# A change to a kernel

A Trainium2 kernel in raw Bass. Each change is traced through the code before it is run; then its result is given, and at the end why.

## The inputs

The reference program's inputs, by name, type and shape:

~~~text
x: float32 [4, 512, 512]
fside_BxS2xS2_0: float32 [4, 512, 512]
ctx_1024: float32 [4, 512, 256]
L0_attn_w_qa: float32 [512, 384]
L0_attn_q_norm_w: float32 [384]
L0_attn_w_qb: float32 [384, 3072]
L0_attn_w_kva: float32 [512, 192]
L0_attn_kv_norm_w: float32 [128]
L0_attn_w_kvb: float32 [128, 4096]
L0_attn_w_o: float32 [2048, 512]
L0_ffn_router_w: float32 [8, 512]
L0_ffn_w1: float32 [8, 512, 128]
L0_ffn_w2: float32 [8, 128, 512]
L0_ffn_w3: float32 [8, 512, 128]
~~~

## The kernel

This version passes the check below. Parts that the changes do not touch are left out, as marked.

~~~python
import concourse.bass as bass
from concourse import mybir
from contextlib import ExitStack
import math
B, L, D = 4, 512, 512
P = 128
TB = L // P
NT = B * TB
DC = D // P
H, DN, DR, DV = 16, 128, 64, 128
QL, KVL = 384, 128
QC = QL // P
AW = QL + KVL + DR
NPAIR = B * H // 2
GH = 8
E, FF = 8, 128
INNER = 256
PSCALE = 4096.0
ROUND = 12582912.0
QMAX = 127.0
def decoder_layer(nc, x, fside, ctxw, w_qa, q_norm_w, w_qb, w_kva, kv_norm_w, w_kvb, w_o,
                  router_w, w1, w2, w3, rope_tab, out):
    fp32, fp16, bf16, u32 = mybir.dt.float32, mybir.dt.float16, mybir.dt.bfloat16, mybir.dt.uint32
    ALU, ACT, AX = mybir.AluOpType, mybir.ActivationFunctionType, mybir.AxisListType
    RMAX = bass.bass_isa.ReduceOp.max
    es = ExitStack()
    def sem(name):
        return es.enter_context(nc.semaphore(name))
    def at(t, off, n):
        return t[:, off:off + n] if isinstance(off, int) else t[:, bass.ds(off, n)]
    x1_dram = nc.dram_tensor("x_after_attention", (B, L, D), fp32, kind="Internal").ap()
    with es:
        ident16 = es.enter_context(nc.sbuf_tensor("ident16", [P, P], fp16))
        identb = es.enter_context(nc.sbuf_tensor("identb", [P, P], bf16))
        identf = es.enter_context(nc.sbuf_tensor("identf", [P, P], fp32))
        maskb = es.enter_context(nc.sbuf_tensor("maskb", [P, P], bf16))
        scal = es.enter_context(nc.sbuf_tensor("scal", [P, 40], fp32))
        banks = [es.enter_context(nc.psum_tensor(f"bank{i}", [P, 512], fp32)) for i in range(8)]
        half = scal[:, 0:4]
        phalf = scal[:, 4:8]
# ... lines 41 to 50 left out
        ARENA = 52200
        arena = es.enter_context(nc.sbuf_tensor("arena", [P, ARENA], fp32))
        place = [0]
        def take(cols, dt=fp32):
            words = cols if dt in (fp32, u32) else (cols + 1) // 2
            a = arena[:, place[0]:place[0] + words]
            place[0] += words
            assert place[0] <= ARENA, place
            return a if dt == fp32 else a.bitcast(dt)
# ... lines 60 to 65 stand in the diff
        CT = take(2 * 2 * (QC + 1) * L, fp16)
# ... lines 67 to 72 stand in the diff
        QR = take(2 * 3 * L, fp16)
        RT1, RT2 = take(TB * 2 * DR), take(TB * 2 * DR)
        RH = take(TB * 2 * 2 * DR, fp16)
        RL = take(TB * 2 * DR, fp16)
        PF = take(2 * L)
        PH = take(2 * 2 * L, fp16)
        PT = take(2 * 2 * TB * L, fp16)
# ... lines 80 to 89 left out
        NEGM, NB, SUM, RC = (small[:, 2 * k:2 * k + 2] for k in range(4))
# ... lines 91 to 97 left out
        place[0] = fixed
# ... lines 99 to 108 left out
        place[0] = end_attn
        const_made = sem("const_made")
        tab_in = sem("tab_in")
        wa_in, wb_in, wk_in, wo_in, nw_in = (sem(n) for n in ("wa_in", "wb_in", "wk_in", "wo_in", "nw_in"))
        normed = sem("normed")
        amax_done, amax_all, units = sem("amax_done"), sem("amax_all"), sem("units")
        wa_hi, wa_lo = sem("wa_hi"), sem("wa_lo")
        hw_hi, hw_lo = sem("hw_hi"), sem("hw_lo")
        hw_t, hw_teb, hw_tek = sem("hw_t"), sem("hw_teb"), sem("hw_tek")
        hw_q, hw_o = sem("hw_q"), sem("hw_o")
        hw_qh, hw_ql, hw_oh, hw_ol = sem("hw_qh"), sem("hw_ql"), sem("hw_oh"), sem("hw_ol")
        dve_set = sem("dve_set")
        xt_in, ln_stat, ln_agg, ln_var, ln_rstd, xn_made, xn_hi, xn_lo = (
            sem(n) for n in ("xt_in", "ln_stat", "ln_agg", "ln_var", "ln_rstd", "xn_made", "xn_hi", "xn_lo"))
        xn_t, xn_te, qa_mm, kv_mm, sq_done, sv_made, srq_made = (
            sem(n) for n in ("xn_t", "xn_te", "qa_mm", "kv_mm", "sq_done", "sv_made", "srq_made"))
        cf_made, ch_hi, ch_lo, kr_own, kr_made, cn_made, ct_t, kr_t, ct_te, kr_te = (
            sem(n) for n in ("cf_made", "ch_hi", "ch_lo", "kr_own", "kr_made", "cn_made", "ct_t", "kr_t", "ct_te", "kr_te"))
        srq_pow = sem("srq_pow")
        s_mm, s_max, s_bias, s_exp, s_rc, s_hi, s_lo, pt_t, pt_te = (
            sem(n) for n in ("s_mm", "s_max", "s_bias", "s_exp", "s_rc", "s_hi", "s_lo", "pt_t", "pt_te"))
        s_r4 = sem("s_r4")
        pv_mm, o_hi, o_lo, qn_mm, qn_hi, qn_lo = (sem(n) for n in ("pv_mm", "o_hi", "o_lo", "qn_mm", "qn_hi", "qn_lo"))
        r_mm, r_rot, r_sum, r_hi, r_split, r_th, r_tl, r_teh, r_tel = (
            sem(n) for n in ("r_mm", "r_rot", "r_sum", "r_hi", "r_split", "r_th", "r_tl", "r_teh", "r_tel"))
        y_mm, y_added, xa_in, xa_out = sem("y_mm"), sem("y_added"), sem("xa_in"), sem("xa_out")
        TRI = ((0, 0), (0, 1), (1, 0))
        S_BANKS, T_BANK, O_BANK, Y_BANK, Q_BANK, R_BANK, P_BANK = (0, 1), 2, 3, 4, 5, 6, 7
        bank16 = [b_[:, :].bitcast(fp16) for b_ in banks]
        bankb = [b_[:, :].bitcast(bf16) for b_ in banks]
# ... lines 139 to 162 left out
        def qn(h, hl, tok, n):
            return QN[:, (h * 2 + hl) * L + tok:(h * 2 + hl) * L + tok + n]
        def qr(par, kind, tok, n):
            return QR[:, (par * 3 + kind) * L + tok:(par * 3 + kind) * L + tok + n]
        def pt(hp, hl, kt, q, n):
            o = ((hp * 2 + hl) * TB + kt) * L + q
            return PT[:, o:o + n]
        def walk(eng, pair):
# ... lines 171 to 176 left out
            with eng.Fori(3, 12) as d:
# ... lines 178 to 180 left out
            with eng.Fori(12, 15) as d:
                for j in range(2):
                    pair(d * 2 + j, j)
            for j in range(2):
                pair(30 + j, j, last=(j == 1))
        PROJECT = {(0, 6): (4, range(0, 4)), (1, 0): (5, range(4, 6)), (1, 3): (5, range(6, 8)),
                   (1, 5): (4, range(0, 1)), (1, 6): (4, range(1, 5)), (0, 0): (5, range(5, 8))}
# ... lines 188 to 238 stand in the diff
            sem(n) for n in ("m_stat", "m_agg", "m_var", "m_rstd", "m_norm", "m_t", "m_t32", "m_tb"))
        m_sc, m_own, m_dz, m_ez, m_w = (sem(n) for n in ("m_sc", "m_own", "m_dz", "m_ez", "m_w"))
# ... lines 241 to 298 stand in the diff
            last.then_inc(late_const, 1)
            with pool.Fori(0, NT) as n:
                pool.wait_ge(m_var, n + 1)
                pool.tensor_tensor(mrs, meps, half[:, 0:1], ALU.pow).then_inc(m_rstd, 1)
                pool.wait_ge(m_dz, n + 1)
# ... lines 304 to 328 stand in the diff
            def silus(n):
                act.wait_ge(m_x, n + 1)
                for k in range(2):
                    last = act.activation(MSG[:, k * 512:(k + 1) * 512], banks[2 + k][:, :], ACT.Silu)
                last.then_inc(m_silu, 1)
            def evac(n):
                act.wait_ge(m_ht, n + 1)
                act.activation(MHT, bankb[6], ACT.Copy).then_inc(m_hte, 1)
# ... lines 337 to 339 left out
            with act.Fori(1, NT - 1) as n:
# ... lines 341 to 343 left out
            silus(NT - 1)
            evac(NT - 2)
            evac(NT - 1)
        def later_dve(dve):
            def chain(sem_, turn, per):
                k = [0]
                def link(ins):
                    k[0] += 1
                    assert k[0] <= per
# ... lines 353 to 433 stand in the diff
                dve.wait_ge(m_stat, n + 1)
                dve.memset(mcar, 0.0)
                dve.bn_aggr(mmv, m6).then_inc(m_agg, 1)
                dve.wait_ge(m_agg, n + 1)
                dve.tensor_scalar(meps, mmv[:, 1:2], 1e-5, None, ALU.add).then_inc(m_var, 1)
                dve.wait_ge(m_rstd, n + 1)
                if not (isinstance(n, int) and n == 0):
                    dve.wait_ge(m_t, n)
                dve.tensor_scalar(MXT, xall(n), mmv[:, 0:1], mrs, ALU.subtract, ALU.mult).then_inc(m_norm, 1)
            def cast(n):
                dve.wait_ge(m_t32, n + 1)
                if not (isinstance(n, int) and n == 0):
                    dve.wait_ge(m_x, n)
                dve.tensor_copy(XTB, XT32).then_inc(m_tb, 1)
            def route(n):
                link = chain(m_own, n, 7)
                dve.wait_ge(m_sc, n + 1)
                link(dve.tensor_copy(SCO, banks[1][:, 0:E]))
                dve.memset(mcar2, 0.0)
                link(dve.max(MX, SCO))
                dve.tensor_tensor(DZ, MX[:, 1:2], MX[:, 0:1], ALU.subtract).then_inc(m_dz, 1)
                link(dve.max_index(IX, MX, SCO))
                link(dve.tensor_copy(IXF, IX))
# ... lines 457 to 463 left out
                dve.tensor_tensor(WV, WV, WV2, ALU.add).then_inc(m_w, 1)
# ... lines 465 to 475 left out
            def add_out(n):
                dve.wait_ge(m_y, n + 1)
                dve.tensor_tensor(xall(n), banks[7][:, :], xall(n), ALU.add).then_inc(m_out, 1)
            dve.wait_ge(late_const, 2)
            dve.wait_ge(rt_t, 1)
            dve.tensor_copy(RT, banks[7][:, 0:DC * E]).then_inc(rt_made, 1)
# ... lines 482 to 488 left out
            with dve.Fori(1, NT - 1) as n:
                norm(n + 1)
                gate(n)
                add_out(n - 1)
                cast(n + 1)
                route(n + 1)
            gate(NT - 1)
# ... lines 496 to 545 stand in the diff
                last = pe.transpose(banks[7][:, q * E:(q + 1) * E], RWN[0:E, q * P:(q + 1) * P], identf[0:E, 0:E])
            last.then_inc(rt_t, 1)
            pe.wait_ge(rt_made, 1)
            pe.wait_ge(w_cast, 3)
            def front(n):
                pe.wait_ge(m_norm, n + 1)
                if not (isinstance(n, int) and n == 0):
                    pe.wait_ge(m_t32, n)
                for q in range(DC):
                    last = pe.transpose(banks[0][:, q * P:(q + 1) * P], MXT[:, q * P:(q + 1) * P], identf[:, :])
                last.then_inc(m_t, 1)
            def router(n):
                pe.wait_ge(m_t32, n + 1)
                for q in range(DC):
                    last = pe.matmul(banks[1][:, 0:E], XT32[:, q * P:(q + 1) * P], RT[:, q * E:(q + 1) * E],
                                     start=(q == 0), stop=(q == DC - 1))
                last.then_inc(m_sc, 1)
            def up(n):
                pe.wait_ge(m_tb, n + 1)
                if not (isinstance(n, int) and n == 0):
                    pe.wait_ge(m_h, n)
                for w, bank in ((W1B, 2), (W3B, 4)):
# ... lines 568 to 604 left out
        def _(sp):
# ... lines 606 to 609 left out
            sp.dma_start(qnw, q_norm_w.rearrange("(c p) -> p c", p=P), allow_slow_non_contiguous=True).then_inc(nw_in, 16)
            sp.dma_start(knw, kv_norm_w.rearrange("(c p) -> p c", p=P), allow_slow_non_contiguous=True).then_inc(nw_in, 16)
            sp.dma_start(SK, w_kvb).then_inc(wk_in, 16)
# ... lines 613 to 616 left out
            sp.dma_start(ROPE, rope_tab).then_inc(tab_in, 16)
            def load_xt(n):
                if isinstance(n, int) and n == 0:
                    sp.wait_ge(hw_lo, H)
                    sp.wait_ge(hw_hi, H)
                    sp.wait_ge(hw_ql, H)
                    sp.wait_ge(hw_ol, H)
                    sp.wait_ge(wa_lo, 1)
                    sp.wait_ge(hw_o, H)
                else:
                    sp.wait_ge(xn_made, n)
                xf = x.rearrange("b l n -> (b l) n")
                src = xf[n * P:(n + 1) * P, :] if isinstance(n, int) else xf[bass.ds(n * P, P), :]
                sp.dma_start(XT, src).then_inc(xt_in, 16)
            def load_xa(b):
                src = x[b] if isinstance(b, int) else x[bass.ds(b, 1)].rearrange("a l n -> (a l) n")
                sp.dma_start(XA.rearrange("p (t n) -> p t n", t=TB),
                             src.rearrange("(t p) n -> p t n", p=P)).then_inc(xa_in, 16)
            def store_xa(b):
                sp.wait_ge(y_added, 8 * b + 8)
                dst = x1_dram[b] if isinstance(b, int) else x1_dram[bass.ds(b, 1)].rearrange("a l n -> (a l) n")
                sp.dma_start(dst.rearrange("(t p) n -> p t n", p=P),
                             XA.rearrange("p (t n) -> p t n", t=TB)).then_inc(xa_out, 16)
                sp.wait_ge(xa_out, 16 * b + 16)
            load_xt(0)
            load_xa(0)
            with sp.Fori(1, TB) as n:
                load_xt(n)
            for d in range(4):
                load_xt(TB + d)
            with sp.Fori(1, 3) as b:
                load_xt(4 * b + 4)
                load_xt(4 * b + 5)
                load_xt(4 * b + 6)
                store_xa(b - 1)
                load_xa(b)
# ... lines 653 to 659 stand in the diff
            pool.memset(half, -0.5).then_inc(const_made, 1)
            pool.memset(phalf, 0.5).then_inc(const_made, 1)
            pool.memset(eone, math.e).then_inc(const_made, 1)
            for t, fill in ((ident16, 1.0), (identb, 1.0), (identf, 1.0)):
                pool.memset(t[:, :], 0.0).then_inc(const_made, 1)
            pool.memset(maskb[:, :], 0.0).then_inc(const_made, 1)
            pool.wait_ge(const_made, 7)
            for t in (ident16, identb, identf):
# ... lines 668 to 673 left out
            def prep_rstd(n):
                pool.wait_ge(ln_var, n + 1)
                pool.tensor_tensor(rstd, veps, half[:, 0:1], ALU.pow).then_inc(ln_rstd, 1)
            def prep_norm(n):
                pool.wait_ge(sv_made, n + 1)
                pool.tensor_tensor(srq, sv, half[:, 0:2], ALU.pow).then_inc(srq_pow, 1)
            def bias(G, g):
# ... lines 681 to 683 left out
            def rope_sum(i):
                pool.wait_ge(r_rot, i + 1)
                pool.tensor_tensor(RT1, RT1, RT2, ALU.add).then_inc(r_sum, 1)
# ... lines 687 to 718 left out
        def _(act):
            act.preload_act_table_set("exp_and_others")
            act.wait_ge(units, 1)
            act.activation(WA[:, 0:DC * AW], SA, ACT.Copy, scale=ainv[:, 0:1]).then_inc(wa_hi, 1)
            def split_head(h, hp):
# ... lines 724 to 728 left out
                src = B3[:, :, h:h + 1, :] if isinstance(h, int) else B3[:, :, bass.ds(h, 1), :]
                src = src.rearrange("p c a n -> p c (a n)")
# ... lines 731 to 733 left out
                dst = R3[:, :, h * DR:(h + 1) * DR] if isinstance(h, int) else R3[:, :, bass.ds(h * DR, DR)]
# ... lines 735 to 740 left out
            def head_products(h):
                act.wait_ge(hw_t, 2 * h + 2)
                act.activation(HKT, bank16[1][:, 0:512], ACT.Copy).then_inc(hw_tek, 1)
                act.wait_ge(hw_q, h + 1)
                q3 = WQ[:, 0:QC * H * DN].rearrange("p (c n) -> p c n", c=QC)
                act.activation(q3[:, :, bass.ds(h * DN, DN)], banks[2][:, 0:384].rearrange("p (c n) -> p c n", c=QC),
                               ACT.Copy).then_inc(hw_qh, 1)
                act.wait_ge(hw_o, h + 1)
                act.activation(at(WO, h * D, D), banks[3][:, :], ACT.Copy).then_inc(hw_oh, 1)
# ... lines 750 to 758 left out
            def prep_hi(n):
# ... lines 760 to 762 left out
                act.activation(XH[:, 0:D], XN, ACT.Copy).then_inc(xn_hi, 1)
            def prep_te(n):
                act.wait_ge(xn_t, n + 1)
                act.activation(XNT, bank16[P_BANK][:, :], ACT.Copy).then_inc(xn_te, 1)
# ... lines 767 to 779 left out
            def prep_cn(n, par, tile):
                act.wait_ge(ch_lo, n + 1)
                act.activation(part_cn(par, tile), CH.rearrange("p (l c) -> p l c", l=2)[:, :, QL:QL + KVL],
                               ACT.Copy).then_inc(cn_made, 1)
            def exps(G, g):
# ... lines 785 to 789 left out
                act.activation(PF[:, (g % 2) * L:(g % 2) * L + n], banks[S_BANKS[g % 2]][:, 0:n], ACT.Exp,
                               bias=NB[:, g % 2:g % 2 + 1], scale=sc_exp,
                               accum_out=SUM[:, g % 2:g % 2 + 1]).then_inc(s_exp, 1)
            def pt_evac(i, g):
# ... lines 794 to 798 left out
                dst = PT[:, hp * 4096:(hp + 1) * 4096].rearrange("p (l k q) -> p l k q", l=2, k=TB)
                src = bank16[T_BANK].rearrange("p (l k q) -> p l k q", l=2, k=TB)
                act.activation(dst[:, :, 0:k + 1, k * P:(k + 1) * P], src[:, :, 0:k + 1, :],
                               ACT.Copy).then_inc(pt_te, 1)
            def out_hi(Hd, gpar, slot):
                act.wait_ge(pv_mm, Hd + 1)
                act.activation(ot(gpar, 0, slot, 0, L), banks[O_BANK][:, :], ACT.Copy).then_inc(o_hi, 1)
            def qn_hi_(Hd, h):
                act.wait_ge(qn_mm, Hd + 1)
                act.activation(qn(h, 0, 0, L), banks[Q_BANK][:, :], ACT.Copy).then_inc(qn_hi, 1)
            def rope_hi(i):
# ... lines 810 to 814 left out
                act.activation(v[:, :, 0, :], RT1.rearrange("p (a d) -> p a d", d=DR), ACT.Copy).then_inc(r_hi, 1)
            def pair(i, j, first=False, last=False, prep=None):
                G = 8 * i
# ... lines 818 to 862 left out
        def _(dve):
# ... lines 864 to 883 left out
            dve.tensor_reduce(amax[:, 4:5], SO, AX.X, ALU.max, apply_absolute_value=True).then_inc(amax_done, 1)
# ... lines 885 to 897 left out
            dve.scalar_tensor_tensor(out=WA[:, DC * AW:2 * DC * AW], in0=SA, scalar=ainv[:, 0:1],
                                     in1=WA[:, 0:DC * AW], op0=ALU.mult, op1=ALU.subtract).then_inc(wa_lo, 1)
            def split_head(h, hp):
                dve.wait_ge(hw_hi, h + 1)
                B3 = SB.rearrange("p (c h n) -> p c h n", c=QC, h=H)
                src = B3[:, :, h:h + 1, :] if isinstance(h, int) else B3[:, :, bass.ds(h, 1), :]
                src = src.rearrange("p c a n -> p c (a n)")
# ... lines 905 to 918 left out
                dve.scalar_tensor_tensor(out=HO[:, o + D:o + 2 * D], in0=at(SO, h * D, D), scalar=ainv[:, 4:5],
                                         in1=HO[:, o:o + D], op0=ALU.mult, op1=ALU.subtract).then_inc(hw_lo, 1)
# ... lines 921 to 1049 left out
            def pair(i, j, first=False, last=False, prep=None):
                G = 8 * i
# ... lines 1052 to 1114 left out
        def _(pe):
# ... lines 1116 to 1347 left out
def kernel(**inputs):
# ... lines 1349 to 1354 left out
    for name in _INS + ['rope_table']:
        a = rope_table() if name == 'rope_table' else _np.ascontiguousarray(inputs[name])
        arrays[f"in_{name}"] = a
        args.append(nc.dram_tensor(f"in_{name}", a.shape, _mybir.dt.from_np(a.dtype), kind="ExternalInput").ap())
    args.append(nc.dram_tensor("out_0", (B, L, D), _mybir.dt.float32, kind="ExternalOutput").ap())
# ... lines 1360 to 1362 left out
~~~

## The check

Each version is built for the chip and then run in the instruction-level simulator with its race detector on. The run must end, and the outputs must be finite and agree with the reference within bounds. A version can fail by a data race, a semaphore race, a deadlock, NaN or inf, wrong values, a read of memory that it has not written, or a refusal by the build. The simulator fills memory that was never written with NaN and refuses most reads of bytes that still belong to an earlier tile.

## Change 1, to the kernel above

~~~diff
--- before.py
+++ after.py
@@ -60,6 +60,7 @@
         WA = take(2 * DC * AW, fp16)
         WQ = take(2 * QC * H * DN, fp16)
         WR = take(2 * QC * H * DR, fp16)
+        early_free = place[0]
         WO = take(2 * H * D, fp16)
         ROPE = take(2 * TB * 2 * DR)
         fixed = place[0]
@@ -67,6 +68,7 @@
         CN = take(2 * 2 * TB * KVL, fp16)
         KR = take(2 * 3 * L, fp16)
         OT = take(2 * 2 * GH * L, fp16)
+        XA_AT = place[0]
         XA = take(TB * D)
         XT = take(D)
         QN = take(2 * 2 * L, fp16)
@@ -188,51 +190,60 @@
         ADD = {(1, 4): 5, (0, 1): 5}
         def started(q):
             return not (isinstance(q, int) and q < 0)
+        XALL_AT = XA_AT - (B - 1) * TB * D
+        XALL = arena[:, XALL_AT:XALL_AT + NT * D]
         place[0] = 0
-        XALL = take(NT * D)
-        W1S, W3S = take(E * D), take(E * D)
+        WF = [take(TB * D) for _ in range(2)]
+        WC = [take(TB * INNER) for _ in range(2)]
+        W1S = take(E * D)
+        assert place[0] <= early_free
+        W3S = take(E * D)
         W1B, W3B, W2B = (take(E * D, bf16) for _ in range(3))
+        moe = place[0]
+        NX = [take(TB * D) for _ in range(2)]
+        HF = [take(TB * D) for _ in range(2)]
+        WSB = [take(D) for _ in range(1)]
+        ones = take(P)
+        assert place[0] <= XALL_AT
+        place[0] = XALL_AT + NT * D
+        SG = [take(TB * INNER) for _ in range(2)]
+        AG = [take(TB * INNER) for _ in range(2)]
+        QX = [take(TB * D, bf16) for _ in range(2)]
+        QXT = [take(DC * L, bf16) for _ in range(2)]
+        QWT = [take(DC * L, bf16) for _ in range(2)]
+        DIAG = [take(2 * D) for _ in range(2)]
+        WSB.append(take(D))
+        RWN = take(D)
         RT = take(DC * E)
-        moe = place[0]
-        WF = take(TB * D)
-        WC = take(TB * INNER)
-        NX = take(TB * D)
-        XS = take(TB * D)
-        HF = take(TB * D)
-        SG = take(TB * INNER)
-        AG = take(TB * INNER)
-        QX = take(TB * D, bf16)
-        QXT, QWT = take(DC * L, bf16), take(DC * L, bf16)
-        DIAG = take(2 * D)
-        WSB = take(D)
-        ones = take(P)
-        sm = take(80)
-        AMT = sm[:, 0:32]
-        AM = sm[:, 32:40]
-        SS, RS = sm[:, 40:44], sm[:, 44:48]
-        XM, WM = sm[:, 48:52], sm[:, 52:56]
-        IV = sm[:, 56:60]
-        q6, qmv, qcar, qeps, qrs = sm[:, 60:66], sm[:, 66:68], sm[:, 68:69], sm[:, 69:70], sm[:, 70:71]
+        sm = [take(92) for _ in range(2)]
+        AMT = [t[:, 0:32] for t in sm]
+        AM = [t[:, 32:40] for t in sm]
+        SS, RS = [t[:, 40:44] for t in sm], [t[:, 44:48] for t in sm]
+        XM, WM = [t[:, 48:52] for t in sm], [t[:, 52:56] for t in sm]
+        IV = [t[:, 56:60] for t in sm]
+        q6, qmv, qcar = sm[0][:, 60:84], sm[1][:, 60:68], sm[1][:, 68:69]
+        qeps, qrs = sm[1][:, 70:74], sm[1][:, 74:78]
         place[0] = moe
         MXT = take(D)
         XT32, XTB = take(D), take(D, bf16)
         MSG = take(E * FF)
         MH = take(E * FF, bf16)
         MHT = take(E * FF, bf16)
-        RWN = take(D)
         ms = take(100)
         m6, mmv, mcar, meps, mrs = ms[:, 0:6], ms[:, 6:8], ms[:, 8:9], ms[:, 9:10], ms[:, 10:11]
         SCO, MX, IXF, IOTA, WV, WV2 = (ms[:, 16 + 8 * k:24 + 8 * k] for k in range(6))
         IX = ms[:, 64:72].bitcast(u32)
         DZ, EZ, DEN, P1, P2, mcar2 = (ms[:, 72 + k:73 + k] for k in range(6))
-        (xall_in, wf_in, wc_in, w13_in, w2_in, rw_in, w_cast) = (
-            sem(n) for n in ("xall_in", "wf_in", "wc_in", "w13_in", "w2_in", "rw_in", "w_cast"))
+        (wf_in, wc_in, w1_in, w3_in, w2_in, rw_in, w_cast) = (
+            sem(n) for n in ("wf_in", "wc_in", "w1_in", "w3_in", "w2_in", "rw_in", "w_cast"))
+        x_in = [sem(f"x_in{b}") for b in range(B - 1)]
         late_const = sem("late_const")
         q_stat, q_agg, q_var, q_rstd, q_norm = (sem(n) for n in ("q_stat", "q_agg", "q_var", "q_rstd", "q_norm"))
         c_t, c_max, c_own, c_pow, c_diag, c_bc = (sem(n) for n in ("c_t", "c_max", "c_own", "c_pow", "c_diag", "c_bc"))
         x_q, x_t, x_te, w_q, w_t, w_te = (sem(n) for n in ("x_q", "x_t", "x_te", "w_q", "w_t", "w_te"))
         qx_r, qw_r, v_diag, v_bc, v_own, l_mm, l_out = (
             sem(n) for n in ("qx_r", "qw_r", "v_diag", "v_bc", "v_own", "l_mm", "l_out"))
+        w_row = sem("w_row")
         act_s, act_m, wsb_made, x2_made = sem("act_s"), sem("act_m"), sem("wsb_made"), sem("x2_made")
         rt_t, rt_made = sem("rt_t"), sem("rt_made")
         m_stat, m_agg, m_var, m_rstd, m_norm, m_t, m_t32, m_tb = (
@@ -241,58 +252,63 @@
         m_x, m_silu, m_h, m_ht, m_hte, m_y, m_out, y_out = (
             sem(n) for n in ("m_x", "m_silu", "m_h", "m_ht", "m_hte", "m_y", "m_out", "y_out"))
         LIN = ((D, 0), (INNER, 1))
+        def batch_of(r, u):
+            return (r * 2 + (u + B - 1)) & (B - 1)
+        def layer_of(r, l, u):
+            return r * 4 + (l * 2 + u)
         def xall(n):
             return at(XALL, n * D, D)
         def later_sync(sp):
-            sp.wait_ge(xa_out, 16 * B)
-            sp.dma_start(XALL.rearrange("p (b t n) -> p b t n", b=B, t=TB),
-                         x1_dram.rearrange("b (t p) n -> p b t n", p=P)).then_inc(xall_in, 16)
-            def load_weights(b):
-                for l, (w, s, done) in enumerate(((fside, WF, wf_in), (ctxw, WC, wc_in))):
-                    if isinstance(b, int):
-                        src = w[b]
-                    else:
-                        src = w[bass.ds(b, 1)].rearrange("a l n -> (a l) n")
-                        sp.wait_ge(w_q, (b * 2 + l - 2) * TB + TB)
-                    sp.dma_start(s.rearrange("p (t n) -> p t n", t=TB),
-                                 src.rearrange("(t p) n -> p t n", p=P)).then_inc(done, 16)
-            load_weights(0)
-            for w, s in ((w1, W1S), (w3, W3S)):
-                for c in range(DC):
-                    sp.dma_start(s.rearrange("p (c e f) -> p c e f", c=DC, e=E)[:, c],
-                                 w[:, c * P:(c + 1) * P, :].rearrange("e p f -> p e f")).then_inc(w13_in, 16)
+            def load_weights(u, l, b, after=None):
+                w, s, done = ((fside, WF, wf_in), (ctxw, WC, wc_in))[l]
+                if after is not None:
+                    sp.wait_ge(w_q, after * TB + TB)
+                    sp.wait_ge(done, 32)
+                sp.dma_start(s[u].rearrange("p (t n) -> p t n", t=TB),
+                             w[b].rearrange("(t p) n -> p t n", p=P)).then_inc(done, 16)
+            sp.wait_ge(qn_mm, 2 * NPAIR)
+            for l in range(2):
+                for u in range(2):
+                    load_weights(u, l, batch_of(0, u))
+            for c in range(DC):
+                sp.dma_start(W1S.rearrange("p (c e f) -> p c e f", c=DC, e=E)[:, c],
+                             w1[:, c * P:(c + 1) * P, :].rearrange("e p f -> p e f")).then_inc(w1_in, 16)
+            sp.wait_ge(y_added, NPAIR)
+            for b in range(B - 1):
+                sp.dma_start(at(XALL, b * TB * D, TB * D).rearrange("p (t n) -> p t n", t=TB),
+                             x1_dram[b].rearrange("(t p) n -> p t n", p=P)).then_inc(x_in[b], 16)
+            sp.dma_start(RWN[0:E, :], router_w).then_inc(rw_in, 16)
+            for c in range(DC):
+                sp.dma_start(W3S.rearrange("p (c e f) -> p c e f", c=DC, e=E)[:, c],
+                             w3[:, c * P:(c + 1) * P, :].rearrange("e p f -> p e f")).then_inc(w3_in, 16)
             sp.wait_ge(w_cast, 1)
             sp.dma_start(W1S.rearrange("p (e n) -> p e n", e=E), w2.rearrange("e p n -> p e n")).then_inc(w2_in, 16)
-            with sp.Fori(1, B) as b:
-                load_weights(b)
-            sp.wait_ge(l_out, B * 2 * TB)
-            sp.wait_ge(qx_r, B * 2 * TB)
-            sp.dma_start(RWN[0:E, :], router_w).then_inc(rw_in, 16)
+            for l in range(2):
+                for u in range(2):
+                    load_weights(u, l, batch_of(1, u), layer_of(0, l, u))
             with sp.Fori(0, NT) as n:
                 sp.wait_ge(m_out, n + 1)
                 sp.dma_start(out.rearrange("b l n -> (b l) n")[bass.ds(n * P, P), :], xall(n)).then_inc(y_out, 16)
             sp.wait_ge(y_out, 16 * NT)
         def later_pool(pool):
-            pool.wait_ge(xa_out, 16 * B)
+            pool.wait_ge(y_added, NPAIR)
             pool.memset(ones, 1.0).then_inc(late_const, 1)
-            pool.wait_ge(w13_in, 2 * DC * 16)
-            pool.tensor_copy(W1B, W1S).then_inc(w_cast, 1)
-            pool.tensor_copy(W3B, W3S).then_inc(w_cast, 1)
-            with pool.Fori(0, B) as b:
-                for t in range(TB):
-                    pool.wait_ge(q_var, b * TB + t + 1)
-                    pool.tensor_tensor(qrs, qeps, half[:, 0:1], ALU.pow).then_inc(q_rstd, 1)
+            with pool.Fori(0, B // 2) as r:
+                for u in range(2):
+                    pool.wait_ge(q_var, r * 2 + u + 1)
+                    pool.tensor_tensor(qrs, qeps, half, ALU.pow).then_inc(q_rstd, 1)
                 for wid, l in LIN:
                     nc_ = wid // P
-                    pool.wait_ge(c_max, b * 2 + l + 1)
-                    pool.tensor_tensor(SS[:, 0:nc_], AM[:, 0:nc_], phalf[:, 0:nc_], ALU.pow).then_inc(c_pow, 1)
+                    for u in range(2):
+                        pool.wait_ge(c_max, layer_of(r, l, u) + 1)
+                        pool.tensor_tensor(SS[u][:, 0:nc_], AM[u][:, 0:nc_], phalf[:, 0:nc_], ALU.pow).then_inc(c_pow, 1)
                     if l == 0:
-                        for t in range(TB):
-                            pool.wait_ge(act_s, b * TB + t + 1)
-                            pool.tensor_tensor(AG[:, t * INNER:(t + 1) * INNER], SG[:, t * INNER:(t + 1) * INNER],
-                                               HF[:, t * D + INNER:(t + 1) * D], ALU.mult).then_inc(act_m, 1)
-            pool.wait_ge(w2_in, 16)
-            pool.tensor_copy(W2B, W1S).then_inc(w_cast, 1)
+                        for u in range(2):
+                            for t in range(TB):
+                                pool.wait_ge(act_s, (r * 2 + u) * TB + t + 1)
+                                pool.tensor_tensor(AG[u][:, t * INNER:(t + 1) * INNER],
+                                                   SG[u][:, t * INNER:(t + 1) * INNER],
+                                                   HF[u][:, t * D + INNER:(t + 1) * D], ALU.mult).then_inc(act_m, 1)
             pool.wait_ge(l_out, B * 2 * TB)
             for e in range(E):
                 last = pool.memset(IOTA[:, e:e + 1], float(e))
@@ -304,25 +320,41 @@
                 pool.tensor_tensor(EZ, eone, DZ, ALU.pow).then_inc(m_ez, 1)
         def later_act(act):
             act.preload_act_table_set("silu_and_others")
-            with act.Fori(0, B) as b:
-                for wid, l in LIN:
-                    c, li = wid // P, b * 2 + l
-                    for kind, made, rounded in ((0, x_q, qx_r), (1, w_q, qw_r)):
-                        for t in range(TB):
-                            act.wait_ge(made, li * TB + t + 1)
-                            s = (XS if kind == 0 else HF)[:, t * D:t * D + wid]
-                            act.activation(QX[:, t * D:t * D + wid], s, ACT.Copy, bias=-ROUND).then_inc(rounded, 1)
-                        tr, te, dst = ((x_t, x_te, QXT), (w_t, w_te, QWT))[kind]
-                        for t in range(TB):
-                            act.wait_ge(tr, li * TB + t + 1)
-                            act.activation(dst.rearrange("p (c q) -> p c q", c=DC)[:, 0:c, t * P:(t + 1) * P],
-                                           bankb[4 + t % 2][:, 0:wid].rearrange("p (c q) -> p c q", c=c),
-                                           ACT.Copy).then_inc(te, 1)
+            act.wait_ge(y_added, NPAIR)
+            act.wait_ge(w1_in, DC * 16)
+            act.activation(W1B, W1S, ACT.Copy).then_inc(w_cast, 1)
+            act.wait_ge(w3_in, DC * 16)
+            act.activation(W3B, W3S, ACT.Copy).then_inc(w_cast, 1)
+            def quantised(r, l, u, kind):
+                wid, li = LIN[l][0], layer_of(r, l, u)
+                c = wid // P
+                made, rounded, tr, te, dst = ((x_q, qx_r, x_t, x_te, QXT), (w_q, qw_r, w_t, w_te, QWT))[kind]
+                stride = wid if kind == 0 else D
+                rows = (NX[u] if l == 0 else AG[u]) if kind == 0 else HF[u]
+                for t in range(TB):
+                    act.wait_ge(made, li * TB + t + 1)
+                    act.activation(QX[u][:, t * D:t * D + wid], rows[:, t * stride:t * stride + wid], ACT.Copy,
+                                   bias=-ROUND).then_inc(rounded, 1)
+                for t in range(TB):
+                    act.wait_ge(tr, li * TB + t + 1)
+                    act.activation(dst[u].rearrange("p (c q) -> p c q", c=DC)[:, 0:c, t * P:(t + 1) * P],
+                                   bankb[4 * u + t % 2][:, 0:wid].rearrange("p (c q) -> p c q", c=c),
+                                   ACT.Copy).then_inc(te, 1)
+            def silu(r, u):
+                for t in range(TB):
+                    act.wait_ge(l_out, layer_of(r, 0, u) * TB + t + 1)
+                    act.activation(SG[u][:, t * INNER:(t + 1) * INNER], HF[u][:, t * D:t * D + INNER], ACT.Silu)\
+                        .then_inc(act_s, 1)
+            with act.Fori(0, B // 2) as r:
+                for l in range(2):
+                    for kind in range(2):
+                        for u in range(2):
+                            quantised(r, l, u, kind)
                     if l == 0:
-                        for t in range(TB):
-                            act.wait_ge(l_out, li * TB + t + 1)
-                            act.activation(SG[:, t * INNER:(t + 1) * INNER], HF[:, t * D:t * D + INNER], ACT.Silu)\
-                                .then_inc(act_s, 1)
+                        for u in range(2):
+                            silu(r, u)
+            act.wait_ge(w2_in, 16)
+            act.activation(W2B, W1S, ACT.Copy).then_inc(w_cast, 1)
             def front(n):
                 act.wait_ge(m_t, n + 1)
                 act.activation(XT32, banks[0][:, :], ACT.Copy).then_inc(m_t32, 1)
@@ -353,81 +385,108 @@
                     ins.then_inc(sem_, 1)
                     dve.wait_ge(sem_, turn * per + k[0])
                 return link
-            dve.wait_ge(xall_in, 16)
+            def norm_batch(r, u):
+                s = r * 2 + u
+                X = at(XALL, batch_of(r, u) * TB * D, TB * D)
+                for t in range(TB):
+                    last = dve.bn_stats(q6[:, 6 * t:6 * t + 6], xall(batch_of(r, u) * TB + t))
+                last.then_inc(q_stat, 1)
+                dve.wait_ge(q_stat, s + 1)
+                dve.memset(qcar, 0.0)
+                for t in range(TB):
+                    last = dve.bn_aggr(qmv[:, 2 * t:2 * t + 2], q6[:, 6 * t:6 * t + 6])
+                last.then_inc(q_agg, 1)
+                dve.wait_ge(q_agg, s + 1)
+                dve.tensor_scalar(qeps, qmv.rearrange("p (t a) -> p t a", a=2)[:, :, 1], 1e-5, None, ALU.add)\
+                    .then_inc(q_var, 1)
+                dve.wait_ge(q_rstd, s + 1)
+                for t in range(TB):
+                    dve.tensor_scalar(NX[u][:, t * D:(t + 1) * D], xall(batch_of(r, u) * TB + t),
+                                      qmv[:, 2 * t:2 * t + 1], qrs[:, t:t + 1], ALU.subtract, ALU.mult)\
+                        .then_inc(q_norm, 1)
+            def scales(r, l, u):
+                wid, li = LIN[l][0], layer_of(r, l, u)
+                c = wid // P
+                link = chain(c_own, li, 5)
+                am = AM[u]
+                for t in range(2 * TB):
+                    a = (TB + t if t < TB else t - TB) * 4
+                    dve.wait_ge(c_t, li * 2 * TB + t + 1)
+                    dve.tensor_reduce(AMT[u][:, a:a + c], banks[4 * u + t % 2][:, 0:wid].rearrange("p (c q) -> p c q", c=c),
+                                      AX.X, ALU.max, apply_absolute_value=True).then_inc(c_bc, 1)
+                dve.wait_ge(c_bc, li * 2 * TB + 2 * TB)
+                for k in range(2):
+                    last = dve.tensor_reduce(am[:, 4 * k:4 * k + c],
+                                             AMT[u][:, 16 * k:16 * k + 16].rearrange("p (t c) -> p c t", c=4)[:, 0:c],
+                                             AX.X, ALU.max)
+                link(last)
+                link(dve.tensor_scalar(am, am, 1e-6, None, ALU.max))
+                link(dve.reciprocal(am[:, 4:4 + c], am[:, 4:4 + c]))
+                dve.tensor_tensor(am[:, 0:c], am[:, 0:c], am[:, 4:4 + c], ALU.mult).then_inc(c_max, 1)
+                dve.wait_ge(c_pow, li + 1)
+                link(dve.tensor_scalar(SS[u][:, 0:c], SS[u][:, 0:c], 1e-6, None, ALU.max))
+                link(dve.reciprocal(RS[u][:, 0:c], SS[u][:, 0:c]))
+                for k, v in ((0, RS[u]), (1, SS[u])):
+                    for q in range(c):
+                        last = dve.tensor_scalar(DIAG[u][:, k * D + q * P:k * D + (q + 1) * P], identf[:, :],
+                                                 v[:, q:q + 1], None, ALU.mult)
+                last.then_inc(c_diag, 1)
+            def quantise(r, l, u, kind):
+                wid, li = LIN[l][0], layer_of(r, l, u)
+                vlink = chain(v_own, li * 2 + kind, 5)
+                src = (NX[u] if l == 0 else AG[u]) if kind == 0 else (WF[u] if l == 0 else WC[u])
+                dst, sc, made = ((src, XM[u], x_q), (HF[u], WM[u], w_q))[kind]
+                m3 = src.rearrange("p (t n) -> p t n", t=TB)
+                d3 = dst.rearrange("p (t n) -> p t n", t=TB)
+                iv = IV[u]
+                dve.wait_ge(v_bc, li * 2 + kind + 1)
+                for t in range(TB):
+                    last = dve.tensor_tensor(d3[:, t, 0:wid], m3[:, t, :], banks[4 * u + 2 + kind][:, 0:wid], ALU.mult)
+                vlink(last)
+                vlink(dve.tensor_reduce(sc, d3[:, :, 0:wid], AX.X, ALU.max, apply_absolute_value=True))
+                vlink(dve.tensor_scalar(sc, sc, 1e-6, 1.0 / QMAX, ALU.max, ALU.mult))
+                vlink(dve.reciprocal(iv, sc))
+                for t in range(TB):
+                    last = dve.tensor_scalar(d3[:, t, 0:wid], d3[:, t, 0:wid], iv[:, t:t + 1], QMAX,
+                                             ALU.mult, ALU.min)
+                vlink(last)
+                for t in range(TB):
+                    dve.tensor_scalar(d3[:, t, 0:wid], d3[:, t, 0:wid], -QMAX, ROUND, ALU.max, ALU.add)\
+                        .then_inc(made, 1)
+                if kind == 1:
+                    for q in range(TB):
+                        last = dve.tensor_scalar(DIAG[u][:, q * P:(q + 1) * P], identf[:, :], WM[u][:, q:q + 1],
+                                                 None, ALU.mult)
+                    last.then_inc(v_diag, 1)
+            def outputs(r, l, u):
+                li = layer_of(r, l, u)
+                dve.wait_ge(w_row, li + 1)
+                dve.tensor_copy(WSB[u], banks[4 * u + 2][:, :]).then_inc(wsb_made, 1)
+                dve.wait_ge(wsb_made, li + 1)
+                dve.wait_ge(qw_r, li * TB + TB)
+                for t in range(TB):
+                    dve.wait_ge(l_mm, li * TB + t + 1)
+                    dve.scalar_tensor_tensor(out=HF[u][:, t * D:(t + 1) * D], in0=banks[4 * u + t % 2][:, :],
+                                             scalar=XM[u][:, t:t + 1], in1=WSB[u], op0=ALU.mult,
+                                             op1=ALU.mult).then_inc(l_out, 1)
+                if l == 1:
+                    dve.wait_ge(l_out, li * TB + TB)
+                    X = at(XALL, batch_of(r, u) * TB * D, TB * D)
+                    dve.tensor_tensor(X, X, HF[u], ALU.add).then_inc(x2_made, 1)
             dve.wait_ge(late_const, 1)
-            with dve.Fori(0, B) as b:
-                for t in range(TB):
-                    n, X = b * TB + t, xall(b * TB + t)
-                    dve.bn_stats(q6, X).then_inc(q_stat, 1)
-                    dve.wait_ge(q_stat, n + 1)
-                    dve.memset(qcar, 0.0)
-                    dve.bn_aggr(qmv, q6).then_inc(q_agg, 1)
-                    dve.wait_ge(q_agg, n + 1)
-                    dve.tensor_scalar(qeps, qmv[:, 1:2], 1e-5, None, ALU.add).then_inc(q_var, 1)
-                    dve.wait_ge(q_rstd, n + 1)
-                    dve.tensor_scalar(NX[:, t * D:(t + 1) * D], X, qmv[:, 0:1], qrs, ALU.subtract, ALU.mult)\
-                        .then_inc(q_norm, 1)
-                for wid, l in LIN:
-                    c, li = wid // P, b * 2 + l
-                    link = chain(c_own, li, 5)
-                    vlink = chain(v_own, li, 10)
-                    src = NX if l == 0 else AG
-                    W = WF if l == 0 else WC
-                    w3d = W.rearrange("p (t n) -> p t n", t=TB)
-                    s3d = src.rearrange("p (t n) -> p t n", t=TB)
-                    for t in range(2 * TB):
-                        dve.wait_ge(c_t, li * 2 * TB + t + 1)
-                        dve.tensor_reduce(AMT[:, t * 4:t * 4 + c], banks[t % 2][:, 0:wid].rearrange("p (c q) -> p c q", c=c),
-                                          AX.X, ALU.max, apply_absolute_value=True).then_inc(c_bc, 1)
-                    dve.wait_ge(c_bc, li * 2 * TB + 2 * TB)
-                    for k in range(2):
-                        last = dve.tensor_reduce(AM[:, 4 * k:4 * k + c],
-                                                 AMT[:, 16 * k:16 * k + 16].rearrange("p (t c) -> p c t", c=4)[:, 0:c],
-                                                 AX.X, ALU.max)
-                    link(last)
-                    link(dve.tensor_scalar(AM, AM, 1e-6, None, ALU.max))
-                    link(dve.reciprocal(AM[:, 4:4 + c], AM[:, 4:4 + c]))
-                    dve.tensor_tensor(AM[:, 0:c], AM[:, 0:c], AM[:, 4:4 + c], ALU.mult).then_inc(c_max, 1)
-                    dve.wait_ge(c_pow, li + 1)
-                    link(dve.tensor_scalar(SS[:, 0:c], SS[:, 0:c], 1e-6, None, ALU.max))
-                    link(dve.reciprocal(RS[:, 0:c], SS[:, 0:c]))
-                    for k, v in ((0, RS), (1, SS)):
-                        for q in range(c):
-                            last = dve.tensor_scalar(DIAG[:, k * D + q * P:k * D + (q + 1) * P], identf[:, :],
-                                                     v[:, q:q + 1], None, ALU.mult)
-                    last.then_inc(c_diag, 1)
-                    for kind, m3, sc, dst, made in ((0, s3d, XM, XS, x_q), (1, w3d, WM, HF, w_q)):
-                        dve.wait_ge(v_bc, li * 3 + kind + 1)
-                        d3 = dst.rearrange("p (t n) -> p t n", t=TB)
-                        for t in range(TB):
-                            last = dve.tensor_tensor(d3[:, t, 0:wid], m3[:, t, :], banks[2 + kind][:, 0:wid], ALU.mult)
-                        vlink(last)
-                        vlink(dve.tensor_reduce(sc, d3[:, :, 0:wid], AX.X, ALU.max, apply_absolute_value=True))
-                        vlink(dve.tensor_scalar(sc, sc, 1e-6, 1.0 / QMAX, ALU.max, ALU.mult))
-                        vlink(dve.reciprocal(IV, sc))
-                        for t in range(TB):
-                            last = dve.tensor_scalar(d3[:, t, 0:wid], d3[:, t, 0:wid], IV[:, t:t + 1], QMAX,
-                                                     ALU.mult, ALU.min)
-                        vlink(last)
-                        for t in range(TB):
-                            dve.tensor_scalar(d3[:, t, 0:wid], d3[:, t, 0:wid], -QMAX, ROUND, ALU.max, ALU.add)\
-                                .then_inc(made, 1)
-                    for q in range(TB):
-                        last = dve.tensor_scalar(DIAG[:, q * P:(q + 1) * P], identf[:, :], WM[:, q:q + 1], None, ALU.mult)
-                    last.then_inc(v_diag, 1)
-                    dve.wait_ge(v_bc, li * 3 + 3)
-                    dve.tensor_copy(WSB, banks[2][:, :]).then_inc(wsb_made, 1)
-                    dve.wait_ge(wsb_made, li + 1)
-                    dve.wait_ge(qw_r, li * TB + TB)
-                    for t in range(TB):
-                        dve.wait_ge(l_mm, li * TB + t + 1)
-                        dve.scalar_tensor_tensor(out=HF[:, t * D:(t + 1) * D], in0=banks[6 + t % 2][:, :],
-                                                 scalar=XM[:, t:t + 1], in1=WSB, op0=ALU.mult,
-                                                 op1=ALU.mult).then_inc(l_out, 1)
-                    if l == 1:
-                        dve.wait_ge(l_out, li * TB + TB)
-                        X = at(XALL, b * TB * D, TB * D)
-                        dve.tensor_tensor(X, X, HF, ALU.add).then_inc(x2_made, 1)
+            for b in range(B - 1):
+                dve.wait_ge(x_in[b], 16)
+            with dve.Fori(0, B // 2) as r:
+                for u in range(2):
+                    norm_batch(r, u)
+                for l in range(2):
+                    for u in range(2):
+                        scales(r, l, u)
+                    for kind in range(2):
+                        for u in range(2):
+                            quantise(r, l, u, kind)
+                    for u in range(2):
+                        outputs(r, l, u)
             dve.wait_ge(x2_made, B)
             def norm(n):
                 dve.bn_stats(m6, xall(n)).then_inc(m_stat, 1)
@@ -496,50 +555,64 @@
             add_out(NT - 2)
             add_out(NT - 1)
         def later_pe(pe):
+            def channels(r, l, u):
+                wid, li = LIN[l][0], layer_of(r, l, u)
+                W, src = (WF[u], NX[u]) if l == 0 else (WC[u], AG[u])
+                pe.wait_ge(wf_in if l == 0 else wc_in, 32 * r + 32)
+                if l == 1:
+                    pe.wait_ge(l_out, (li - 1) * TB)
+                for t in range(2 * TB):
+                    if t >= TB:
+                        pe.wait_ge(q_norm if l == 0 else act_m, (r * 2 + u) * TB + t - TB + 1)
+                    if t >= 2:
+                        pe.wait_ge(c_bc, li * 2 * TB + t - 1)
+                    for q in range(wid // P):
+                        a = (W if t < TB else src)[:, (t % TB) * wid + q * P:(t % TB) * wid + (q + 1) * P]
+                        last = pe.transpose(banks[4 * u + t % 2][:, q * P:(q + 1) * P], a, identf[:, :])
+                    last.then_inc(c_t, 1)
+            def spread(r, l, u):
+                wid, li = LIN[l][0], layer_of(r, l, u)
+                pe.wait_ge(c_diag, li + 1)
+                for k in range(2):
+                    pe.matmul(banks[4 * u + 2 + k][:, 0:wid], ones, DIAG[u][:, k * D:k * D + wid],
+                              start=True, stop=True).then_inc(v_bc, 1)
+            def quantised_t(r, l, u, kind):
+                wid, li = LIN[l][0], layer_of(r, l, u)
+                rounded, done, te = ((qx_r, x_t, x_te), (qw_r, w_t, w_te))[kind]
+                for t in range(TB):
+                    pe.wait_ge(rounded, li * TB + t + 1)
+                    if t >= 2:
+                        pe.wait_ge(te, li * TB + t - 1)
+                    elif kind == 1:
+                        pe.wait_ge(x_te, li * TB + TB)
+                    for q in range(wid // P):
+                        last = pe.transpose(bankb[4 * u + t % 2][:, q * P:(q + 1) * P],
+                                            QX[u][:, t * D + q * P:t * D + (q + 1) * P], identb[:, :])
+                    last.then_inc(done, 1)
+            def layer(r, l, u):
+                c, li = LIN[l][0] // P, layer_of(r, l, u)
+                pe.wait_ge(v_diag, li + 1)
+                pe.matmul(banks[4 * u + 2][:, :], ones, DIAG[u][:, 0:D], start=True, stop=True).then_inc(w_row, 1)
+                pe.wait_ge(w_te, li * TB + TB)
+                for t in range(TB):
+                    if t >= 2:
+                        pe.wait_ge(l_out, li * TB + t - 1)
+                    for q in range(c):
+                        last = pe.matmul(banks[4 * u + t % 2][:, :], QXT[u][:, q * L + t * P:q * L + (t + 1) * P],
+                                         QWT[u][:, q * L:(q + 1) * L], start=(q == 0), stop=(q == c - 1))
+                    last.then_inc(l_mm, 1)
             pe.wait_ge(late_const, 1)
-            with pe.Fori(0, B) as b:
-                for wid, l in LIN:
-                    c, li = wid // P, b * 2 + l
-                    W = WF if l == 0 else WC
-                    src = NX if l == 0 else AG
-                    for t in range(2 * TB):
-                        if l == 0 and t < TB:
-                            pe.wait_ge(q_norm, b * TB + t + 1)
-                        elif t < TB:
-                            pe.wait_ge(act_m, b * TB + t + 1)
-                        elif t == TB:
-                            pe.wait_ge(wf_in if l == 0 else wc_in, 16 * b + 16)
-                        if t >= 2:
-                            pe.wait_ge(c_bc, li * 2 * TB + t - 1)
-                        for q in range(c):
-                            a = (src if t < TB else W)[:, (t % TB) * wid + q * P:(t % TB) * wid + (q + 1) * P]
-                            last = pe.transpose(banks[t % 2][:, q * P:(q + 1) * P], a, identf[:, :])
-                        last.then_inc(c_t, 1)
-                    pe.wait_ge(c_diag, li + 1)
-                    for k in range(2):
-                        pe.matmul(banks[2 + k][:, 0:wid], ones, DIAG[:, k * D:k * D + wid], start=True, stop=True)\
-                            .then_inc(v_bc, 1)
-                    for kind, rounded, done, te in ((0, qx_r, x_t, x_te), (1, qw_r, w_t, w_te)):
-                        for t in range(TB):
-                            pe.wait_ge(rounded, li * TB + t + 1)
-                            if t >= 2:
-                                pe.wait_ge(te, li * TB + t - 1)
-                            elif kind == 1:
-                                pe.wait_ge(x_te, li * TB + TB)
-                            for q in range(c):
-                                last = pe.transpose(bankb[4 + t % 2][:, q * P:(q + 1) * P],
-                                                    QX[:, t * D + q * P:t * D + (q + 1) * P], identb[:, :])
-                            last.then_inc(done, 1)
-                    pe.wait_ge(v_diag, li + 1)
-                    pe.matmul(banks[2][:, :], ones, DIAG[:, 0:D], start=True, stop=True).then_inc(v_bc, 1)
-                    pe.wait_ge(w_te, li * TB + TB)
-                    for t in range(TB):
-                        if t >= 2:
-                            pe.wait_ge(l_out, li * TB + t - 1)
-                        for q in range(c):
-                            last = pe.matmul(banks[6 + t % 2][:, :], QXT[:, q * L + t * P:q * L + (t + 1) * P],
-                                             QWT[:, q * L:(q + 1) * L], start=(q == 0), stop=(q == c - 1))
-                        last.then_inc(l_mm, 1)
+            with pe.Fori(0, B // 2) as r:
+                for l in range(2):
+                    for u in range(2):
+                        channels(r, l, u)
+                    for u in range(2):
+                        spread(r, l, u)
+                    for kind in range(2):
+                        for u in range(2):
+                            quantised_t(r, l, u, kind)
+                    for u in range(2):
+                        layer(r, l, u)
             pe.wait_ge(rw_in, 16)
             pe.wait_ge(x2_made, B)
             for q in range(DC):
@@ -653,7 +726,6 @@
                 load_xt(4 * b + 7)
             store_xa(2)
             load_xa(3)
-            store_xa(3)
             later_sync(sp)
         @block.gpsimd
         def _(pool):
~~~

### Trace

1. Inventory of the diff.
   - Layout: adds `early_free` and `XA_AT`. `XALL` is placed so that batch 3 lies on `XA`. Most late buffers get two copies by `u`. `RWN` moves out of the MoE area.
   - Semaphores: `x_in[b]`, `w1_in`, `w3_in` and `w_row` are new. `xall_in` and `w13_in` go. `batch_of` and `layer_of` index the work.
   - Sync: weight loads start after `qn_mm`, x1 reloads batches 0 to 2 after `y_added`, and `store_xa(3)` goes.
   - Pool: waits on `y_added`, pow is 4 wide, and the casts leave.
   - Act: takes the casts and gets `quantised` and `silu`.
   - DVE: `norm_batch`, `scales`, `quantise`, `outputs`. The chain on `v_own` becomes 5 per turn, turn `li * 2 + kind`.
   - PE: `channels`, `spread`, `quantised_t`, `layer`, on banks 4u to 4u+3.

2. Layout, in 4-byte words.
   - Early part: WA 2304, WQ to 8448, WR to 11520, which is `early_free`. WO to 19712, ROPE to 20736. CT to 24832, CN to 25856, KR to 27392, OT to 35584, so `XA_AT` = 35584. XALL_AT = 35584 - 6144 = 29440 and XALL ends at 37632.
   - Late part: WF to 4096, WC to 6144, W1S to 10240, within 11520. W3S to 14336, three casts to 20480, NX to 24576, HF to 28672, WSB[0] to 29184, ones to 29312, within 29440.
   - Above XALL: SG 39680, AG 41728, QX 43776, QXT 45824, QWT 47872, DIAG 49920, WSB[1] 50432, RWN 50944, RT 50976, sm 51160. The limit is 52200, so 1040 words (4160 bytes) remain. The asserts hold.
   - MoE overlay from 20480: 512+512+256+1024+512+512+100 ends at 23908, inside NX. It stays clear of XALL.

3. Do the early weight loads overwrite live data? They wait on `qn_mm` ≥ 64, with NPAIR = 32 and two heads per pair. W1S at 6144 to 10240 covers the end of WQ and part of WR. The last WQ read is behind that count. Whether the last rope projection from WR is issued on PE before the last `qn_mm` lies in lines left out, so this stays unsettled.

4. Is x1 complete without `store_xa(3)`? `store_xa(b)` waits on its own `xa_out` at 16b+16, so batches 0 to 2 have landed before `later_sync` reads them. Batch 3 remains in XA, finished at `y_added` = 32, since `8 * b + 8` at b = 3 gives 32. DVE waits on all three `x_in`, which follow that wait on sync. XALL over OT is written only after the last y product. The order holds.

5. `norm_batch`, r=0: batch_of gives 3 for u=0 and 0 for u=1. At r=1 it gives 1 and 2. `q_var` reaches 1 then 2, and pool waits for 1 then 2. `qrs` for u=1 is overwritten only after `q_var` = 2, which DVE raises behind the NX writes of u=0. `q_norm` rises by 4 per batch, and PE waits for (r*2+u)*4 + t-3. These counts agree.

6. `channels` against `scales`, r=0, l=0. For li=0, PE transposes t=0,1 into banks 0,1, then t=2 waits `c_bc` ≥ 1. For li=1 it uses banks 4,5, and t=2 waits `c_bc` ≥ 9, met as DVE runs u=1. `wf_in` ≥ 32 is both full loads. The first four tiles are weights and DVE puts them at AMT 16 onward, the weight half. The chain on `c_own` has five links (reduce, clamp, reciprocal, clamp, reciprocal), turns 0,1,2,3 in program order. u=0 ends at 5, and u=1 waits for 6 to 10. That chain runs through.

7. `spread`: PE raises `v_bc` to 1,2 for u=0 and 3,4 for u=1. `quantise` waits `li * 2 + kind + 1`: 1 for (u0,k0), 3 for (u1,k0), 2 for (u0,k1), 4 for (u1,k1). All can be met, because a different engine supplies the count in advance. Does the same formula work for `v_own`, whose increments come from DVE itself?

8. The chain does `ins.then_inc(sem_, 1)` then `dve.wait_ge(sem_, turn * per + k[0])`. In `quantise` it is built as `vlink = chain(v_own, li * 2 + kind, 5)`, with five vlink calls: product, reduce, clamp, reciprocal, scale. The DVE loop is `for kind in range(2): for u in range(2): quantise(r, l, u, kind)`, kind outside.
   - First call, r=0 l=0 kind=0 u=0: li=0, turn 0. Waits 1,2,3,4,5 against values 1 to 5. It ends with `v_own` = 5.
   - Second call, kind=0 u=1: `layer_of(0, 0, 1)` = 1, turn 2. The first vlink raises `v_own` from 5 to 6, then waits for 2*5+1 = 11.

9. Can another instruction bring 11? `v_own` is raised in the printed text only by this chain on DVE, and the name occurs nowhere in pool, act, PE or sync of the changed part. DVE is held at its own wait, so the next increment is never reached. The value stays at 6.

10. What the others do then. ACT finishes `quantised(0,0,0,0)` and waits for `x_q` ≥ 5. PE finishes `quantised_t` for u=0 and waits for `qx_r` ≥ 5. Pool waits on `act_s`. Sync waits in `load_weights` for `w_q` ≥ 4. All depend on DVE passing the wait, so the kernel cannot end.

11. Remaining places, briefly. `w_row` replaces the third `v_bc` increment, and `outputs` waits li+1, in order. Bank 4u+2 is rewritten by `layer` after `v_diag`, behind both product reads on DVE. The AG rows use stride `wid` and kind 0 in place. The casts of W1S and W3S on ACT follow `w1_in` ≥ 64 and `w3_in` ≥ 64, and w2 waits for `w_cast` ≥ 1 before overwriting W1S. No earlier certain fault appears. The `&` on a loop register in `batch_of` depends on the builder, and the pages for the chip do not bear on it.

12. Weighing. The wait at 11 with the value at 6 holds on every schedule, in the first trip of the late loop. Open before it are only the unseen order of the WR reads against the early W1S load and the register `&`, both merely possible. The forecast is that DVE stops for ever on `v_own` in the second `quantise` call.

Verdict before the run: it deadlocks (chance of passing: 2 in 100).

### Result

The version deadlocked.

~~~text
DeadlockException: Deadlock detected!
simulate(): machine quiescent with 16 timeline(s) still parked — deadlock:
  Core 0: DVE waits for an instruction of its own.
  The program has branches, so an instruction said to be still to come may never run.
  Core 0: DVE is stuck at I-5000 (TensorReduce, kernel.py:446): v_own (Sem212) is 6 and must be >= 11. DVE I-4959 (TensorTensor, kernel.py:444) adds 1 on each pass of its loop, and DVE is stuck in that loop at I-5000; 39 more instructions would add to it.
  Core 0: PE is stuck at I-12613 (Matmult, kernel.py:589): qx_r (Sem208) is 4 and must be >= 5. ACT I-2048 (Activation, kernel.py:336) adds 1 on each pass of its loop, and ACT is stuck in tha
~~~

## Trying a fix

Step 8 names the fault: `v_own` is 6 after the second `quantise` call's first link, and `li * 2 + kind` asks for 11. PE's `qx_r` at 4 follows from it; the message is cut after that. The turn must count calls as the loops make them, `kind` outside `u`.

~~~diff
--- before.py
+++ after.py
@@ -434,5 +434,5 @@
             def quantise(r, l, u, kind):
                 wid, li = LIN[l][0], layer_of(r, l, u)
-                vlink = chain(v_own, li * 2 + kind, 5)
+                vlink = chain(v_own, layer_of(r, l, 0) * 2 + (kind * 2 + u), 5)
                 src = (NX[u] if l == 0 else AG[u]) if kind == 0 else (WF[u] if l == 0 else WC[u])
                 dst, sc, made = ((src, XM[u], x_q), (HF[u], WM[u], w_q))[kind]
~~~

The turns become 0, 1, 2, 3 within a layer, 4 to 7 in the next, and 8 onward in the second trip, so each base is five times the calls already made. `v_bc` may keep its old formula, since PE raises it in `li` order. No space or semaphore is added. The remaining risk is a hidden race, chiefly the early `W1S` load over `WR`, whose last reads stand in left-out lines; the printed counts otherwise agree. Chance of passing: 88 in 100.

The patched version passed the check.

The run passes: the stop on `v_own` is gone, and no second fault showed behind it in the simulator; the patched version was not run on a chip. The patch cures the fault: each link still waits for its own increment, and the two interleaved copies stay. It gives up nothing of the change. The printed lines show no other place to mend. The pass does not show the left-out reads of `WA`, `WQ` and `WR`, over which the early loads of `WF`, `WC` and `W1S` are placed.

## Why change 1 failed

`chain` waits for `turn * per + k[0]` on a count that its own engine raises, so, with `per` links in every turn, turns must be 0, 1, 2 and so on in issue order. A turn that is too high stops the engine, and one that is too low lets the wait pass before its own increment. Before the change one chain, `chain(v_own, li, 10)`, covered both kinds of a layer, and `li` followed the loops.

A chip would hang too (not run): the Trainium skill's page on debugging hangs lists unsatisfiable semaphore waits as a cause.

The trace in hindsight. Steps 8 and 9 decided it, and they hold. Step 10's account of PE matches the message as well. Step 3 rested on left-out lines for the last reads of WQ and WR, and its claim that the last WQ read "is behind that count" was not shown there. It also left out that `WF` lies over all of `WA`, so step 12 was too narrow in naming only the `WR` reads and the `&` as open. The patched version keeps the early loads and the `&` in `batch_of`. The build therefore accepts the `&`, and the simulator's race detector found nothing at those loads.

To carry over. When the loops around a cumulative self-wait change, as here by a loop over two interleaved copies, list its turn numbers in issue order. Check that they start at 0 and rise by one, and that every turn makes `per` increments. A wait fed in advance by another engine, such as `v_bc` here, can tolerate an order that a self-fed chain cannot.
